# A change to a kernel

A Trainium2 kernel in raw Bass. Each change is traced through the code before it is run; then its result is given, and at the end why.

## The inputs

From the reference program:

~~~python
kernel_name = 'mk_decoder_postln_d2_seqx_r4_5a7e97'
~~~

The reference program's inputs, by name, type and shape:

~~~text
x: float32 [8, 256, 256]
ctx_1024: float32 [8, 256, 256]
L0_attn_in_proj: float32 [256, 64]
L0_attn_out_proj: float32 [64, 256]
L0_attn_frequencies: float32 [64]
L0_attn_decays: float32 [64]
L0_attn_ss_W: float32 [256, 256]
L0_attn_ss_b: float32 [256]
L0_attn_gate_W: float32 [256, 256]
L0_attn_gate_b: float32 [256]
L0_attn_fin_W: float32 [256, 256]
L0_attn_fin_b: float32 [256]
L0_xattn_Wq: float32 [256, 256]
L0_xattn_Wk: float32 [256, 256]
L0_xattn_Wv: float32 [256, 256]
L0_xattn_Wo: float32 [256, 256]
L0_ffn_w_up: float32 [8, 1024, 256]
L0_ffn_w_down: float32 [8, 256, 1024]
L0_ffn_b_up: float32 [8, 1024]
L0_ffn_b_down: float32 [8, 256]
L0_ffn_w_router: float32 [8, 256]
L1_attn_w_qkv: float32 [256, 768]
L1_xattn_Wq: float32 [256, 256]
L1_xattn_bq: float32 [256]
L1_xattn_Wk: float32 [256, 256]
L1_xattn_bk: float32 [256]
L1_xattn_Wv: float32 [256, 256]
L1_xattn_bv: float32 [256]
L1_xattn_Wo: float32 [256, 256]
L1_xattn_bo: float32 [256]
L1_ffn_rw1: float32 [256, 256]
L1_ffn_rb1: float32 [256]
L1_ffn_rw2: float32 [256, 8]
L1_ffn_rb2: float32 [8]
L1_ffn_we1: float32 [8, 256, 1024]
L1_ffn_be1: float32 [8, 1024]
L1_ffn_we2: float32 [8, 1024, 256]
L1_ffn_be2: float32 [8, 256]
~~~

## The kernel

This version passes the check below. Parts that the changes do not touch are left out, as marked.

~~~python
from contextlib import ExitStack
import numpy as np
import concourse.bass as bass
from concourse import mybir
F32 = mybir.dt.float32
BF16 = mybir.dt.bfloat16
I32 = mybir.dt.int32
U32 = mybir.dt.uint32
ALU = mybir.AluOpType
ACT = mybir.ActivationFunctionType
AX = mybir.AxisListType
P = 128
B, S, D = 8, 256, 256
N = B * S
NT = N // P
QT = S // P
KC = D // P
NH, DK = 16, 16
HP = NH // 2
# ... lines 20 to 22 left out
E, U, TOPK = 8, 1024, 2
UC = U // P
# ... lines 25 to 28 left out
STEP = 16
class Core:
    def __init__(self, nc, stack):
        self.nc = nc
        self.stack = stack
# ... lines 34 to 39 left out
    def sb(self, name, shape, dtype=F32):
        return self.stack.enter_context(self.nc.sbuf_tensor(name, shape, dtype))
    def ps(self, name, shape=(P, 512), dtype=F32):
        return self.stack.enter_context(self.nc.psum_tensor(name, list(shape), dtype))
    def sem(self, name):
        self.sems.append(self.nc.alloc_semaphore(name))
        return self.sems[-1]
def fold(ap, n):
    return ap.rearrange("p (n c) -> p n c", n=n)
def spread(ap, n, axis):
    shape = list(ap.shape)
    shape.insert(axis, n)
    return ap.unsqueeze(axis).broadcast_to(shape)
def batch_of(x_all, i):
    step = QT * D // STEP
    return x_all[:, bass.ds(i * step, QT * D)]
# ... lines 56 to 58 left out
def wait_reuse(engine, sem, value):
    if not (isinstance(value, int) and value <= 0):
        engine.wait_ge(sem, value)
def each_batch(engine, body, last=(B - 1) * STEP):
    body(0)
    with engine.Fori(STEP, last + 1, STEP) as i:
        body(i)
class Norm:
# ... lines 67 to 72 left out
        self.summed = core.sem(f"{tag}_summed")
# ... lines 74 to 77 left out
        self.done = core.sem(f"{tag}_done")
        self.carrier = core.sem(f"{tag}_norm_carrier")
    def vector_moments(self, nc, dve, i):
        dve.wait_ge(self.summed, i + STEP)
        for qt in range(QT):
# ... lines 83 to 86 left out
        for qt in range(QT):
            last = nc.vector.bn_aggr(self.moments[:, qt, :], self.stats[:, qt, :])
        last.then_inc(self.moments_ready, STEP)
    def pool_rstd(self, nc, pool, i, minus_half):
        pool.wait_ge(self.moments_ready, i + STEP)
        nc.gpsimd.tensor_scalar(self.var[:, :], self.moments[:, :, 1], EPS, None, ALU.add)\
            .then_inc(self.var_ready, STEP)
        pool.wait_ge(self.var_ready, i + STEP)
        nc.gpsimd.tensor_tensor(self.rstd[:, :], self.var[:, :], minus_half[:, 0:QT], ALU.pow)\
            .then_inc(self.rstd_ready, STEP)
    def vector_scale(self, nc, dve, i, x_all, batch=None):
        dve.wait_ge(self.rstd_ready, i + STEP)
        for qt in range(QT):
            last = nc.vector.tensor_scalar(tile_of(x_all, i if batch is None else batch, qt),
                                           self.y[:, qt, :], self.moments[:, qt, 0:1],
                                           self.rstd[:, qt:qt + 1],
                                           ALU.subtract, ALU.mult)
        last.then_inc(self.done, STEP)
def kernel_spectrum(nc, a, g, mx):
    with ExitStack() as stack:
        core = Core(nc, stack)
# ... lines 108 to 122 left out
        const = core.sb("const", [P, 4 * P + 3 + NH // KC])
# ... lines 124 to 126 left out
        loaded = core.sem("p0_loaded")
# ... lines 128 to 133 left out
        with nc.Block() as block:
            @block.sync
            def _(sp):
                sp.dma_start(mode[:, 0:1], a["decays"]).then_inc(loaded, 16)
                sp.dma_start(mode[:, 1:2], a["frequencies"]).then_inc(loaded, 16)
                sp.dma_start(lag[:, :], a["lag"]).then_inc(loaded, 16)
                sp.dma_start(w_in[:, :], a["in_projT"]).then_inc(loaded, 16)
                sp.dma_start(w_out[:, :], a["out_proj"]).then_inc(loaded, 16)
                mx.load_transforms(sp, a)
                mx.load_weights(sp, a)
# ... lines 144 to 162 left out
            def _(dve):
# ... lines 164 to 191 left out
                nc.vector.tensor_tensor(modes[:, :], wave[:, :], decay_env[:, :], ALU.mult).then_inc(v, 1)
                dve.wait_ge(spec_done, 1)
                half = KC * D
                nc.vector.tensor_copy(mx.spec_re[:, :], re_ps[:, 0:half])
                nc.vector.tensor_copy(mx.spec_re2[:, :], re_ps[:, 0:half])
                nc.vector.tensor_copy(mx.spec_im[:, :], im_ps[:, 0:half]).then_inc(v, 1)
# ... lines 198 to 215 left out
            def _(pool):
                nc.gpsimd.memset(g.minus_half[:, :], -0.5)
                nc.gpsimd.memset(g.minus_one[:, :], -1.0)
                nc.gpsimd.memset(g.ones16[:, :], 1.0)
                nc.gpsimd.memset(g.ones_row[:, :], 1.0)
                pool.wait_ge(g.const_loaded, 16)
                nc.gpsimd.tensor_copy(g.ident[:, :], const[:, 0:P])
                nc.gpsimd.tensor_copy(g.ident16[:, :], const[:, 0:P])
                nc.gpsimd.tensor_copy(g.before16[:, :], const[:, P:2 * P])
                for h in range(2):
                    nc.gpsimd.tensor_copy(g.causal16[:, h, :], const[:, 2 * P:3 * P])
                nc.gpsimd.tensor_copy(g.pair_mask[:, :], const[:, 3 * P:3 * P + 2])
# ... lines 228 to 233 stand in the diff
        xb = core.sb("m_xb", [P, QT, D])
        xT = core.sb("m_xT", [P, KC, S])
        prod = core.sb("m_prod", [P, 4, KC * D])
        yf = core.sb("m_yf", [P, NF, D])
        yT = core.sb("m_yT", [P, KC, S])
        ssT = core.sb("m_ssT", [P, KC, S])
        gateT = core.sb("m_gateT", [P, KC, S])
        mixT = core.sb("m_mixT", [P, KC, S])
        xr = core.sb("m_xr", [P, QT, D])
        norm = Norm(core, "m")
        ps_xT, ps_re, ps_im, ps_gate, ps_y, ps_ss, ps_out = (core.ps(f"m_ps{n}") for n in range(7))
        xb_ready, xT_ps, xT_ready, u_ps, prod_ready, yf_ready = (
            core.sem(f"m_{n}") for n in ("xb_ready", "xT_ps", "xT_ready", "u_ps", "prod_ready", "yf_ready"))
        gate_ps, gate_ready, y_ps, yT_ready, ss_ps, ss_ready, mix_ready, out_ps, xr_ready = (
            core.sem(f"m_{n}") for n in ("gate_ps", "gate_ready", "y_ps", "yT_ready", "ss_ps", "ss_ready",
                                         "mix_ready", "out_ps", "xr_ready"))
        last_base = (B - 1) * STEP
        with nc.Block() as block:
            @block.sync
            def _(sp):
                load_later(sp)
            @block.gpsimd
            def _(pool):
# ... lines 257 to 263 left out
                def back(i):
                    wait_reuse(pool, norm.summed, i)
                    nc.gpsimd.tensor_tensor(xr[:, :, :], fold(batch_of(g.x_all, i), QT),
                                            spread(mx.fin_b[:, :], QT, 1), ALU.add).then_inc(xr_ready, STEP)
                pool.wait_ge(g.x_loaded, 16)
                pool.wait_ge(mx.loaded, mx.loads)
# ... lines 270 to 278 left out
            def _(pe):
                def front(j):
                    pe.wait_ge(xb_ready, j + STEP)
# ... lines 282 to 303 left out
                def inverse(i):
# ... lines 305 to 320 left out
                def project(i):
# ... lines 322 to 342 left out
            def _(act):
                def take(j):
                    act.wait_ge(xT_ps, j + STEP)
                    wait_reuse(act, gate_ps, j)
                    nc.scalar.activation(xT[:, :, :], fold(ps_xT[:, :], KC), ACT.Copy).then_inc(xT_ready, STEP)
# ... lines 348 to 376 left out
            def _(dve):
                def take(j):
                    wait_reuse(dve, u_ps, j)
                    nc.vector.tensor_copy(xb[:, :, :].rearrange("p t c -> p (t c)"), batch_of(g.x_all, j))\
                        .then_inc(xb_ready, STEP)
# ... lines 382 to 395 left out
                def back(i, following=None):
                    dve.wait_ge(out_ps, i + STEP)
                    dve.wait_ge(xr_ready, i + STEP)
                    wait_reuse(dve, norm.done, i)
                    nc.vector.tensor_tensor(norm.y[:, :, :], fold(ps_out[:, :], QT), xr[:, :, :], ALU.add)\
                        .then_inc(norm.summed, STEP)
# ... lines 402 to 406 left out
                dve.wait_ge(mx.loaded, mx.loads)
                take(0)
                spectrum(0)
                take(STEP)
                def batch(i):
                    spectrum(i + STEP)
                    mix(i)
                    back(i, i + 2 * STEP)
                each_batch(dve, batch, last_base - 2 * STEP)
                spectrum(last_base)
                mix(last_base - STEP)
# ... lines 418 to 423 stand in the diff
    HALF = UNITS // KC
    PAIRS = HP // KC
    GROUP = 1 if top else PAIRS
    PROBS = 2 if top else 4
    TURNED = 2 * GROUP
    LAG = 1 if top else 2
    AHEAD = 2 if top else 3
    def unit(u):
        u %= UNITS
        return u // HALF, u // PAIRS % QT, u % PAIRS
    def keys(qt):
        return qt + 1 if causal else QT
    with ExitStack() as stack:
        core = Core(nc, stack)
        xb = core.sb(f"{tag}_xb", [P, QT, D])
        xT = core.sb(f"{tag}_xT", [P, KC, S])
        cT = core.sb(f"{tag}_cT", [P, KC, S]) if cross else xT
        qT = core.sb(f"{tag}_qT", [P, KC, S])
        kz = core.sb(f"{tag}_kz", [P, KC, 2 if top else NH // KC, S])
        val = core.sb(f"{tag}_val", [P, QT, HP * 4 * DK])
# ... lines 444 to 449 left out
        inverse = core.sb(f"{tag}_inverse", [P, PROBS, 2])
        neg_max = core.sb(f"{tag}_neg_max", [P, 4, 2])
        ctxT = core.sb(f"{tag}_ctxT", [P, KC, S])
# ... lines 453 to 460 left out
        carrier = core.sem(f"{tag}_carrier")
        bq_ready = core.sem(f"{tag}_bq_ready")
        norm = Norm(core, tag)
# ... lines 464 to 466 left out
        j_bank = [core.ps(f"{tag}_j{n}") for n in range(2)]
        (xb_ready, cT_loaded, xT_ps, xT_ready, q_ready, qk_ps, k_ready, v_ps, v_ready, s_ps, s_read, max_ready,
         topk_ready, top_step, neg_ready, kept_ready, dropped_ready, subtracted, inverse_ready, p_ready, tp_ps,
         pt_ready, av_ps, ctx_ready, o_ps, residual_ready, val_zeroed, bk_ready) = (
            core.sem(f"{tag}_{n}") for n in (
# ... lines 472 to 475 left out
        last_base = (B - 1) * STEP
        def probT(u):
            if top:
                return turned_weights[:, u % TURNED, :, :, :]
            _, qt, j = unit(u)
# ... lines 481 to 483 left out
        def o_bank(m):
            return o_banks[m][:, 0:S] if len(o_banks) == KC else o_banks[0][:, m * S:(m + 1) * S]
        def batches(engine, body):
            body(0, 0, True, False)
            assert (B - 2) % AHEAD == 0
            with engine.Fori(STEP, last_base - AHEAD * STEP + 1, AHEAD * STEP) as i:
                for n in range(AHEAD):
                    body(i + n * STEP if n else i, (n + 1) % AHEAD, False, False)
            body(last_base, (B - 1) % AHEAD, False, True)
        with nc.Block() as block:
            @block.sync
            def _(sp):
                def load(j):
                    wait_reuse(sp, v_ps, j)
                    b_rows = KC * P // STEP
                    src = a["ctxT"][bass.ds(j * b_rows, KC * P), :]
                    sp.dma_start(cT[:, :, :], src.rearrange("(k p) s -> p k s", p=P)).then_inc(cT_loaded, 16)
# ... lines 501 to 506 left out
            def _(pool):
                def take(j):
                    wait_reuse(pool, xT_ps, j)
                    nc.gpsimd.tensor_copy(xb[:, :, :].rearrange("p t c -> p (t c)"), batch_of(g.x_all, j))\
                        .then_inc(xb_ready, STEP)
                def residual(i):
# ... lines 513 to 538 left out
                def body(i, n, first, last):
# ... lines 540 to 550 left out
            def _(pe):
                def turn_x(j):
                    pe.wait_ge(xb_ready, j + STEP)
                    wait_reuse(pe, v_ready, j)
                    for k in range(KC):
                        for t in range(QT):
                            last = nc.tensor.transpose(j_bank[1][:, k * S + t * P:k * S + (t + 1) * P],
                                                       xb[:, t, k * P:(k + 1) * P], g.ident[:, :])
                    last.then_inc(xT_ps, STEP)
# ... lines 560 to 575 left out
                def project_v(j, m, t):
# ... lines 577 to 588 left out
                def score(i, n, u):
                    m, qt, j = unit(u)
# ... lines 591 to 595 left out
                    seen = keys(qt) * P
                    out = fold(s_bank(n, u)[:, :], 2)[:, :, 0:seen]
                    if top:
                        rows = slice(32 * j, 32 * j + 32)
                        moving = kz[rows, m, :, 0:seen]
                    else:
                        rows = slice(0, P)
# ... lines 603 to 700 left out
                def take_x(j):
                    act.wait_ge(xT_ps, j + STEP)
                    wait_reuse(act, v_ps, j)
                    nc.scalar.activation(xT[:, :, :], fold(j_bank[1][:, :], KC), ACT.Copy)\
                        .then_inc(xT_ready, STEP)
# ... lines 706 to 775 left out
                def context(i, m):
                    act.wait_ge(av_ps, i + (m + 1) * HALF)
                    if m == 0:
                        wait_reuse(act, o_ps, i)
                    nc.scalar.activation(ctxT[:, m, :], o_bank(m), ACT.Copy).then_inc(ctx_ready, HALF)
# ... lines 781 to 822 left out
                def maxima(i, n, u):
                    seen = keys(unit(u)[1]) * P
                    dve.wait_ge(s_ps, i + u + 1)
                    nc.vector.tensor_reduce(neg_max[:, u % 4, :], fold(s_bank(n, u)[:, :], 2)[:, :, 0:seen],
                                            AX.X, ALU.max, negate=True).then_inc(max_ready, 1)
# ... lines 828 to 859 left out
                def add(i):
                    dve.wait_ge(o_ps, i + STEP)
                    dve.wait_ge(residual_ready, i + STEP)
                    nc.vector.tensor_tensor(norm.y[:, :, :], fold(j_bank[0][:, :], QT), norm.y[:, :, :], ALU.add)\
                        .then_inc(norm.summed, STEP)
# ... lines 865 to 899 left out
        core = Core(nc, stack)
        xb = core.sb(f"{tag}_xb", [P, 2, QT, D])
        xT = core.sb(f"{tag}_xT", [P, 2, KC, S])
# ... lines 903 to 905 left out
        xb_ready, xT_ps, xT_ready, hid_ps, hid_ready, logit_ps, logit_ready, x_stored = (
            core.sem(f"{tag}_{n}") for n in ("xb_ready", "xT_ps", "xT_ready", "hid_ps", "hid_ready", "logit_ps",
                                             "logit_ready", "x_stored"))
        with nc.Block() as block:
            @block.sync
            def _(sp):
                w.load(sp)
                sp.dma_start(x_rows.rearrange("(t p) c -> p t c", p=P), fold(g.x_all[:, :], NT))\
                    .then_inc(x_stored, 16)
                sp.dma_start(r.bias_up[:, :], w.b_up.broadcast_to([P, E * U])).then_inc(r.bias_loaded, 16)
                sp.wait_ge(x_stored, 16)
# ... lines 917 to 988 left out
                def take(i, s):
                    wait_reuse(dve, xT_ps, i - STEP)
                    nc.vector.tensor_copy(xb[:, s, :, :].rearrange("p t c -> p (t c)"), batch_of(g.x_all, i))\
                        .then_inc(xb_ready, STEP)
# ... lines 993 to 1018 left out
        core = Core(nc, stack)
        top8 = core.sb(f"{tag}_top8", [P, NT, 8])
        index = core.sb(f"{tag}_index", [P, NT, 8], U32)
# ... lines 1022 to 1027 left out
        tiles = core.sb(f"{tag}_tiles", [P, 6, E])
# ... lines 1029 to 1033 left out
        at = core.sb(f"{tag}_at", [P, 3, TOPK * NT])
# ... lines 1035 to 1040 left out
        v, exp_ready, count_ps, hot_ready, placed_ready, token_ps = (
            core.sem(f"{tag}_{n}") for n in ("vector_step", "exp_ready", "count_ps", "hot_ready",
                                             "placed_ready", "token_ps"))
# ... lines 1044 to 1056 left out
            def _(act):
                act.wait_ge(v, 2)
                nc.scalar.activation(gap[:, 1, :], gap[:, 0, :], ACT.Exp).then_inc(exp_ready, 1)
# ... lines 1060 to 1156 left out
def expert_phase(nc, g, tag, r, b_down, x_rows, ys, func):
    with ExitStack() as stack:
        core = Core(nc, stack)
        xg = core.sb(f"{tag}_xg", [P, D])
        xgT = core.sb(f"{tag}_xgT", [P, KC, P])
        index = core.sb(f"{tag}_index", [P, 1], U32)
# ... lines 1163 to 1166 left out
        raw = core.sb(f"{tag}_raw", [P, U])
# ... lines 1168 to 1174 left out
        carrier, index_ready, raw_ready = (core.sem(f"{tag}_{n}") for n in ("carrier", "index_ready",
                                                                            "raw_ready"))
# ... lines 1177 to 1179 left out
        CH = U // 512
        last_tile = ROUTED - 1
        with nc.Block() as block:
# ... lines 1183 to 1213 left out
            def _(sp):
                sp.dma_start(bias_down[:, :], b_down.broadcast_to([P, E * D])).then_inc(bias_down_loaded, 16)
            @block.tensor
            def _(pe):
                def take(j):
                    pe.wait_ge(xg_loaded, (j + 1) * 16)
                    wait_reuse(pe, xgT_ready, j)
                    for k in range(KC):
                        last = nc.tensor.transpose(x_bank[:, k * P:(k + 1) * P], xg[:, k * P:(k + 1) * P],
                                                   g.ident[:, :])
                    last.then_inc(xgT_ps, 1)
# ... lines 1225 to 1279 left out
            def _(dve):
                def take(j):
                    dve.wait_ge(xgT_ps, j + 1)
                    wait_reuse(dve, up_ps, j * CH)
                    nc.vector.tensor_copy(xgT[:, :, :], fold(x_bank[:, 0:KC * P], KC)).then_inc(xgT_ready, 1)
                def turned(j):
                    for c in range(CH):
# ... lines 1287 to 1289 left out
                        half = UC // CH
# ... lines 1291 to 1325 left out
def combine_phase(nc, g, tag, r, ys, twice, out):
    with ExitStack() as stack:
        core = Core(nc, stack)
        rows = core.sb(f"{tag}_rows", [P, 2, TOPK, QT, D])
# ... lines 1330 to 1333 left out
        loaded = [core.sem(f"{tag}_loaded{n}") for n in range(2)]
        stored = core.sem(f"{tag}_stored")
        per_batch = TOPK * 16
        with nc.Block() as block:
            @block.scalar
            def _(act):
                def load(j, s):
                    wait_reuse(act, norms[s].summed, (j - s * STEP) // 2)
                    for k in range(TOPK):
                        act.dma_start(rows[:, s, k, :, :], ys[bass.ds(j * (S // STEP) + k * N, S), :]
                                      .rearrange("(t p) c -> p t c", p=P)).then_inc(loaded[s], 16)
# ... lines 1345 to 1350 left out
            def _(pool):
                with pool.Fori(0, B // 2 * STEP, STEP) as half:
                    for norm in norms:
                        norm.pool_rstd(nc, pool, half, g.minus_half)
            @block.vector
            def _(dve):
                def weigh(p, s):
                    i, half, norm = p + s * STEP, p // 2, norms[s]
# ... lines 1359 to 1388 left out
            def _(sp):
                if out is not None:
                    def store(p):
                        for s in range(2):
                            sp.wait_ge(norms[s].done, p // 2 + STEP)
                            sp.dma_start(out[bass.ds((p + s * STEP) * (S // STEP), S), :]
                                         .rearrange("(t p) c -> p t c", p=P),
                                         fold(batch_of(g.x_all, p + s * STEP), QT)).then_inc(stored, 16)
# ... lines 1397 to 1399 left out
                    sp.wait_ge(stored, B * 16)
class Weights:
    def __init__(self, core, a, tag, mats=(), cols=(), rows=(), narrow=()):
        self.loaded = core.sem(f"{tag}_loaded")
        self.parts = []
        tiles = {}
# ... lines 1406 to 1415 left out
        self.loads = 16 * len(self.parts)
        self.wq, self.wk, self.wv, self.wo = (tiles.get(name) for name in ("wq", "wk", "wv", "wo"))
        self.bq, self.bk, self.bv, self.bo = (tiles.get(name) for name in ("bq", "bk", "bv", "bo"))
        self.router, self.rw1, self.rb1, self.rb2 = (tiles.get(name) for name in ("router", "rw1", "rb1", "rb2"))
    def load(self, queue):
        for tile, source in self.parts:
            queue.dma_start(tile, source).then_inc(self.loaded, 16)
class Routing:
    def __init__(self, core, layer):
# ... lines 1425 to 1428 left out
        self.tokens = core.sb(f"{tag}_tokens", [P, ROUTED], U32)
        self.results = core.sb(f"{tag}_results", [P, ROUTED], U32)
        self.bias_up = core.sb(f"{tag}_bias_up", [P, E * U])
        self.logits = core.sb(f"{tag}_logits", [P, NT, E])
        self.bias_loaded = core.sem(f"{tag}_bias_loaded")
class Shared:
    def __init__(self, nc, core, a):
        self.nc, self.a = nc, a
        self.x_all = core.sb("x_all", [P, NT * D])
        self.w_up = core.sb("w_up", [P, E * KC * U])
        self.w_down = core.sb("w_down", [P, E * UC * D])
        self.ident = core.sb("ident", [P, P])
        self.ident16 = core.sb("ident16", [P, P], BF16)
# ... lines 1442 to 1447 stand in the diff
        self.row = core.sb("row", [P, 1])
        self.minus_half = core.sb("minus_half", [P, QT])
        self.ones_row = core.sb("ones_row", [1, P])
        self.minus_one = core.sb("minus_one", [P, 2])
        self.x_loaded = core.sem("x_loaded")
        self.const_loaded = core.sem("const_loaded")
        self.experts_loaded = core.sem("experts_loaded")
    def load_experts(self, queue, up, down):
        for e in range(E):
            queue.dma_start(fold(self.w_up[:, e * KC * U:(e + 1) * KC * U], KC),
                            up[e].rearrange("(k p) u -> p k u", p=P)).then_inc(self.experts_loaded, 16)
            queue.dma_start(fold(self.w_down[:, e * UC * D:(e + 1) * UC * D], UC),
                            down[e].rearrange("(n p) c -> p n c", p=P)).then_inc(self.experts_loaded, 16)
class Mixer:
    def __init__(self, core):
# ... lines 1463 to 1473 left out
        self.dft_loaded = core.sem("dft_loaded")
        self.loaded = core.sem("mixer_loaded")
        self.loads = 7 * 16
# ... lines 1477 to 1479 left out
    def load_transforms(self, queue, a):
        queue.dma_start(fold(self.idft[:, :], NF), a["idft"].rearrange("(t p) f -> p t f", p=P))\
            .then_inc(self.loaded, 16)
    def load_weights(self, queue, a):
        for tile, name, n in ((self.gate_w, "gate_wT", KC), (self.ss_w, "ss_wT", KC), (self.fin_w, "fin_wT", KC)):
            queue.dma_start(fold(tile[:, :], n), a[name].rearrange("(t p) f -> p t f", p=P))\
                .then_inc(self.loaded, 16)
        queue.dma_start(self.ss_b[:, :], a["ss_b"]).then_inc(self.loaded, 16)
        queue.dma_start(self.gate_b[:, :], a["gate_b"]).then_inc(self.loaded, 16)
        queue.dma_start(self.fin_b[:, :], a["fin_b"].broadcast_to([P, D])).then_inc(self.loaded, 16)
def decoder(nc, a, out):
    x_rows = [nc.dram_tensor(f"x_rows{n}", (N, D), F32) for n in range(2)]
    ys = [nc.dram_tensor(f"ys{n}", (TOPK * N + P, D), F32) for n in range(2)]
    with ExitStack() as stack:
        core = Core(nc, stack)
        g = Shared(nc, core, a)
        with ExitStack() as first:
            w0 = Weights(Core(nc, first), a, "c0", mats=(("wq", "L0_wqT"), ("wk", "L0_wkT"),
                                                         ("wv", "L0_wvT"), ("wo", "L0_woT")))
            with ExitStack() as early:
                mx = Mixer(Core(nc, early))
                def load_later(sp):
                    w0.load(sp)
# ... lines 1503 to 1517 stand in the diff
                         cols=(("bq", "L1_bq"), ("bk", "L1_bk")), rows=(("bv", "L1_bv"), ("bo", "L1_bo")))
            attention_phase(nc, a, g, "c1", wc, cross=True, causal=False, top=True,
                            project=True, scale=DK ** -0.5, load_own=True)
        experts(nc, a, g, 1, x_rows[1], ys[1], out)
def experts(nc, a, g, layer, x_rows, ys, out):
    with ExitStack() as stack:
        core = Core(nc, stack)
        r = Routing(core, layer)
        if layer == 0:
            w = Weights(core, a, "t0", narrow=(("router", "L0_router"),))
# ... lines 1528 to 1536 left out
def _laid_out(i):
# ... lines 1538 to 1550 left out
    const = np.zeros((P, 4 * P + 3 + NH // KC), np.float32)
# ... lines 1552 to 1598 left out
~~~

## The check

Each version is built for the chip and then run in the instruction-level simulator with its race detector on. The run must end, and the outputs must be finite and agree with the reference within bounds. A version can fail by a data race, a semaphore race, a deadlock, NaN or inf, wrong values, a read of memory that it has not written, or a refusal by the build. The simulator fills memory that was never written with NaN and refuses most reads of bytes that still belong to an earlier tile.

## Change 1, to the kernel above

~~~diff
--- before.py
+++ after.py
@@ -228,6 +228,9 @@
                 nc.gpsimd.tensor_copy(g.head_mask[:, :], const[:, 3 * P + 2:3 * P + 2 + NH // KC])
                 nc.gpsimd.tensor_copy(g.iota[:, :], const[:, 3 * P + 2 + NH // KC:-1])
                 nc.gpsimd.tensor_copy(g.row[:, :], const[:, 4 * P + 2 + NH // KC:])
+                for h in range(2):
+                    nc.gpsimd.tensor_scalar(g.causalT16[:, h, :], const[:, 3 * P + 2 + NH // KC:-1],
+                                            const[:, 4 * P + 2 + NH // KC:], -1e30, ALU.is_lt, ALU.mult)
 def mixer_phase(nc, a, g, mx, load_later):
     with ExitStack() as stack:
         core = Core(nc, stack)
@@ -418,6 +421,425 @@
                 back(last_base - STEP)
                 mix(last_base)
                 back(last_base)
+def twin_attention(nc, a, g, tag, w, *, cross, causal, project, scale, load_own=False, prefetch=None):
+    PAIRS = 4
+    HALF = 2 * PAIRS
+    WIDE = 2 * DK
+    ORDER = ("s0", "t0", "t1", "s1")
+    BANKS = ((0, 1, 2, 3), (4, 5, 0, 1), (2, 3, 4, 5), (0, 1, 2, 3),
+             (4, 5, 0, 1), (2, 3, 4, 5), (0, 1, 2, 3), (0, 1, 4, 5))
+    def first_key(qt):
+        return (qt + 1) * P if causal else S
+    def first_query(kt):
+        return kt * P if causal else 0
+    with ExitStack() as stack:
+        core = Core(nc, stack)
+        xb = core.sb(f"{tag}_xb", [P, QT, D])
+        xT = core.sb(f"{tag}_xT", [P, KC, S])
+        cT = core.sb(f"{tag}_cT", [P, KC, S]) if cross else xT
+        both = core.sb(f"{tag}_both", [P, KC, 2, S])
+        alone = core.sb(f"{tag}_alone", [P, KC, 2, 2, S])
+        val = core.sb(f"{tag}_val", [P, QT, NH * WIDE])
+        probT = core.sb(f"{tag}_probT", [P, QT, PAIRS, 2, S])
+        neg_max = core.sb(f"{tag}_neg_max", [P, KC, 2 * QT, PAIRS])
+        left = core.sb(f"{tag}_left", [P, 2, 2 * QT, PAIRS])
+        pieces = core.sb(f"{tag}_pieces", [P, 2 * QT, P], BF16)
+        maxT = core.sb(f"{tag}_maxT", [P, 2, S], BF16)
+        raw = core.sb(f"{tag}_raw", [P, QT * S])
+        inverse = core.sb(f"{tag}_inverse", [P, KC, NH])
+        ctx = core.sb(f"{tag}_ctx", [P, QT, D])
+        ctxT = core.sb(f"{tag}_ctxT", [P, KC, S]) if project else None
+        norm = Norm(core, tag)
+        banks = [core.ps(f"{tag}_b{n}") for n in range(6)]
+        o_bank = core.ps(f"{tag}_o")
+        j_bank = core.ps(f"{tag}_j")
+        (xb_ready, cT_loaded, xT_ps, xT_ready, qk_ps, qk_ready, v_ps, v_ready, s_ps, max_ready, split, pieces_ready,
+         max_ps, maxT_ready, t_ps, exp_ready, av_ps, raw_ready, token_ps, inverse_ready, ctx_ready, ct_ps,
+         ctxT_ready, tail_ps, filled) = (
+            core.sem(f"{tag}_{n}") for n in (
+                "xb_ready", "cT_loaded", "xT_ps", "xT_ready", "qk_ps", "qk_ready", "v_ps", "v_ready", "s_ps",
+                "max_ready", "split", "pieces_ready", "max_ps", "maxT_ready", "t_ps", "exp_ready", "av_ps",
+                "raw_ready", "token_ps", "inverse_ready", "ctx_ready", "ct_ps", "ctxT_ready", "tail_ps", "filled"))
+        last_base = (B - 1) * STEP
+        def earlier(i, m):
+            return (i, 0) if m else (i - STEP, 1)
+        def batches(engine, body):
+            body(0, 0, False)
+            body(STEP, 1, False)
+            with engine.Fori(2 * STEP, last_base - STEP + 1, STEP) as i:
+                body(i, 2, False)
+            body(last_base, 2, True)
+        with nc.Block() as block:
+            @block.sync
+            def _(sp):
+                def load(j):
+                    wait_reuse(sp, v_ps, j)
+                    b_rows = KC * P // STEP
+                    src = a["ctxT"][bass.ds(j * b_rows, KC * P), :]
+                    sp.dma_start(cT[:, :, :], src.rearrange("(k p) s -> p k s", p=P)).then_inc(cT_loaded, 16)
+                if cross:
+                    each_batch(sp, load)
+                if prefetch is not None:
+                    sp.wait_ge(w.loaded, w.loads)
+                    prefetch(sp)
+            @block.gpsimd
+            def _(pool):
+                def take(j):
+                    wait_reuse(pool, xT_ps, j)
+                    nc.gpsimd.tensor_copy(xb[:, :, :].rearrange("p t c -> p (t c)"), batch_of(g.x_all, j))\
+                        .then_inc(xb_ready, STEP)
+                def split_maxima(i, m):
+                    base = i + m * HALF
+                    pool.wait_ge(max_ready, base + HALF)
+                    wait_reuse(pool, max_ps, base)
+                    nc.gpsimd.tensor_copy(pieces[:, :, 0:P:32], neg_max[:, m, :, :]).then_inc(split, 2)
+                    pool.wait_ge(split, base + 2)
+                    nc.gpsimd.tensor_tensor(left[:, 0, :, :], neg_max[:, m, :, :], pieces[:, :, 0:P:32],
+                                            ALU.subtract).then_inc(split, 2)
+                    pool.wait_ge(split, base + 4)
+                    nc.gpsimd.tensor_copy(pieces[:, :, 1:P:32], left[:, 0, :, :]).then_inc(split, 2)
+                    pool.wait_ge(split, base + 6)
+                    nc.gpsimd.tensor_tensor(left[:, 1, :, :], left[:, 0, :, :], pieces[:, :, 1:P:32],
+                                            ALU.subtract).then_inc(split, 2)
+                    pool.wait_ge(split, base + 8)
+                    nc.gpsimd.tensor_copy(pieces[:, :, 2:P:32], left[:, 1, :, :]).then_inc(pieces_ready, HALF)
+                def residual(i):
+                    pool.wait_ge(ctx_ready, i + STEP)
+                    wait_reuse(pool, norm.done, i)
+                    nc.gpsimd.tensor_tensor(norm.y[:, :, :], ctx[:, :, :], fold(batch_of(g.x_all, i), QT), ALU.add)\
+                        .then_inc(norm.summed, STEP)
+                take(0)
+                nc.gpsimd.memset(pieces[:, :, :], 0.0).then_inc(filled, 1)
+                nc.gpsimd.memset(val[:, :, :], 1.0).then_inc(filled, 1)
+                pool.wait_ge(filled, 2)
+                def body(i, age, last):
+                    if not last:
+                        take(i + STEP)
+                    if project and age > 1:
+                        norm.pool_rstd(nc, pool, i - 2 * STEP, g.minus_half)
+                    split_maxima(i, 0)
+                    if not project and age > 0:
+                        residual(i - STEP)
+                    split_maxima(i, 1)
+                    if not project and age > 0:
+                        norm.pool_rstd(nc, pool, i - STEP, g.minus_half)
+                batches(pool, body)
+                if project:
+                    norm.pool_rstd(nc, pool, last_base - STEP, g.minus_half)
+                else:
+                    residual(last_base)
+                norm.pool_rstd(nc, pool, last_base, g.minus_half)
+            @block.tensor
+            def _(pe):
+                def turn_x(j):
+                    pe.wait_ge(xb_ready, j + STEP)
+                    for k in range(KC):
+                        for t in range(QT):
+                            last = nc.tensor.transpose(j_bank[:, k * S + t * P:k * S + (t + 1) * P],
+                                                       xb[:, t, k * P:(k + 1) * P], g.ident[:, :])
+                    last.then_inc(xT_ps, STEP)
+                def project_qk(j, m):
+                    for k in range(KC):
+                        nc.tensor.matmul(j_bank[:, 0:S], w.wq[:, k * D + m * P:k * D + (m + 1) * P],
+                                         xT[:, k, :], start=k == 0, stop=k == KC - 1)
+                    for k in range(KC):
+                        last = nc.tensor.matmul(j_bank[:, S:2 * S], w.wk[:, k * D + m * P:k * D + (m + 1) * P],
+                                                cT[:, k, :], start=k == 0, stop=k == KC - 1)
+                    last.then_inc(qk_ps, HALF)
+                def project_v(j):
+                    for t in range(QT):
+                        for k in range(KC):
+                            last = nc.tensor.matmul(j_bank[:, t * D:(t + 1) * D], cT[:, k, t * P:(t + 1) * P],
+                                                    w.wv[:, k * D:(k + 1) * D], start=k == 0, stop=k == KC - 1)
+                    last.then_inc(v_ps, STEP)
+                def bank_free(i, m, name, j):
+                    at = m * 4 + ORDER.index(name)
+                    absent = {0: (1, 2), B * STEP: (0,)}.get(i, ()) if isinstance(i, int) else ()
+                    n = at - 1
+                    while n in absent or BANKS[at][j] not in BANKS[n % 8]:
+                        n -= 1
+                    user, member = ORDER[n % 4], BANKS[n % 8].index(BANKS[at][j])
+                    base, half = (i if n >= 0 else i - STEP), n % 8 // 4
+                    if user[0] == "s":
+                        wait_reuse(pe, max_ready, base + half * HALF + int(user[1]) * PAIRS + member + 1)
+                    else:
+                        base, half = earlier(base, half)
+                        wait_reuse(pe, exp_ready, base + half * HALF + int(user[1]) * PAIRS + member + 1)
+                    return banks[BANKS[at][j]]
+                def score(i, m, qt):
+                    seen = first_key(qt)
+                    if qt == 0:
+                        pe.wait_ge(qk_ready, i + (m + 1) * HALF)
+                    used = []
+                    for j in range(PAIRS):
+                        rows = slice(32 * j, 32 * j + 32)
+                        used.append(fold(bank_free(i, m, f"s{qt}", j)[:, :], 2))
+                        last = nc.tensor.matmul(used[j][:, :, 0:seen], both[rows, m, 0, qt * P:(qt + 1) * P],
+                                                alone[rows, m, :, 1, 0:seen], start=True, stop=not causal)
+                        if not causal:
+                            last.then_inc(s_ps, 1)
+                    if causal:
+                        for j in range(PAIRS):
+                            nc.tensor.matmul(used[j][:, :, qt * P:(qt + 1) * P], g.ident16[:, :],
+                                             g.causal16[:, :, :], start=False, stop=True).then_inc(s_ps, 1)
+                def turn_maxima(i, m):
+                    pe.wait_ge(pieces_ready, i + (m + 1) * HALF)
+                    for c in range(2 * QT):
+                        last = nc.tensor.matmul(j_bank[:, c * P:(c + 1) * P], pieces[:, c, :], g.ident16[:, :],
+                                                start=True, stop=True)
+                    last.then_inc(max_ps, HALF)
+                def mirror(i, m, kt, at):
+                    seen = first_query(kt)
+                    used = []
+                    for j in range(PAIRS):
+                        rows = slice(32 * j, 32 * j + 32)
+                        used.append(fold(bank_free(at[0], at[1], f"t{kt}", j)[:, :], 2))
+                        nc.tensor.matmul(used[j][:, :, seen:S], both[rows, m, 1, kt * P:(kt + 1) * P],
+                                         alone[rows, m, :, 0, seen:S], start=True, stop=False)
+                    if causal:
+                        for j in range(PAIRS):
+                            nc.tensor.matmul(used[j][:, :, kt * P:(kt + 1) * P], g.ident16[:, :],
+                                             g.causalT16[:, :, :], start=False, stop=False)
+                    if kt == 0:
+                        pe.wait_ge(maxT_ready, i + (m + 1) * HALF)
+                    for j in range(PAIRS):
+                        rows = slice(32 * j, 32 * j + 32)
+                        nc.tensor.matmul(used[j][:, :, seen:S], g.ones16[rows, :], maxT[rows, :, seen:S],
+                                         start=False, stop=True).then_inc(t_ps, 1)
+                def gather(i, m):
+                    pe.wait_ge(v_ready, i + STEP)
+                    wait_reuse(pe, raw_ready, i + m * HALF)
+                    pe.wait_ge(exp_ready, i + (m + 1) * HALF)
+                    regions = ((0, P, 1), (P, S, 2)) if causal else ((0, S, QT),)
+                    for t in range(2):
+                        for begin, end, tiles in regions:
+                            for kt in range(tiles):
+                                for hh in range(4):
+                                    head = m * HALF + t * 4 + hh
+                                    last = nc.tensor.matmul(
+                                        o_bank[32 * hh:32 * hh + 32, t * S + begin:t * S + end],
+                                        val[:, kt, head * WIDE:(head + 1) * WIDE],
+                                        probT[:, kt, 2 * t + hh // 2, hh % 2, begin:end],
+                                        start=kt == 0, stop=kt == tiles - 1)
+                    last.then_inc(av_ps, HALF)
+                def to_tokens(i, m):
+                    pe.wait_ge(raw_ready, i + (m + 1) * HALF)
+                    for qt in range(QT):
+                        for t in range(2):
+                            c = (qt * 2 + t) * P
+                            last = nc.tensor.transpose(j_bank[:, c:c + P],
+                                                       raw[:, t * S + qt * P:t * S + (qt + 1) * P], g.ident[:, :])
+                    last.then_inc(token_ps, HALF)
+                def turn_context(i):
+                    pe.wait_ge(ctx_ready, i + STEP)
+                    for k in range(KC):
+                        for t in range(QT):
+                            last = nc.tensor.transpose(j_bank[:, k * S + t * P:k * S + (t + 1) * P],
+                                                       ctx[:, t, k * P:(k + 1) * P], g.ident[:, :])
+                    last.then_inc(ct_ps, STEP)
+                def tail(i):
+                    pe.wait_ge(ctxT_ready, i + STEP)
+                    for qt in range(QT):
+                        for k in range(KC):
+                            last = nc.tensor.matmul(j_bank[:, qt * D:(qt + 1) * D], ctxT[:, k, qt * P:(qt + 1) * P],
+                                                    w.wo[:, k * D:(k + 1) * D], start=k == 0, stop=k == KC - 1)
+                    last.then_inc(tail_ps, STEP)
+                turn_x(0)
+                pe.wait_ge(w.loaded, w.loads)
+                if cross:
+                    pe.wait_ge(cT_loaded, STEP)
+                pe.wait_ge(xT_ready, STEP)
+                project_qk(0, 0)
+                pe.wait_ge(filled, 2)
+                def body(i, age, last):
+                    score(i, 0, 0)
+                    if age > 0:
+                        if project and age > 1:
+                            pe.wait_ge(ctxT_ready, i - STEP)
+                        to_tokens(i - STEP, 0)
+                        pe.wait_ge(ctx_ready, i - STEP + HALF)
+                        turn_maxima(i - STEP, 1)
+                        mirror(i - STEP, 1, 0, (i, 0))
+                        if project and age > 1:
+                            tail(i - 2 * STEP)
+                        mirror(i - STEP, 1, 1, (i, 0))
+                    if project and age > 1:
+                        pe.wait_ge(norm.summed, i - STEP)
+                    project_qk(i, 1)
+                    score(i, 0, 1)
+                    if age > 0:
+                        gather(i - STEP, 1)
+                    pe.wait_ge(qk_ready, i + STEP)
+                    project_v(i)
+                    score(i, 1, 0)
+                    pe.wait_ge(v_ready, i + STEP)
+                    if age > 0:
+                        to_tokens(i - STEP, 1)
+                        pe.wait_ge(ctx_ready, i)
+                    turn_maxima(i, 0)
+                    mirror(i, 0, 0, (i, 1))
+                    if not last:
+                        turn_x(i + STEP)
+                    mirror(i, 0, 1, (i, 1))
+                    if not last:
+                        if cross:
+                            pe.wait_ge(cT_loaded, i + 2 * STEP)
+                        pe.wait_ge(xT_ready, i + 2 * STEP)
+                        project_qk(i + STEP, 0)
+                    score(i, 1, 1)
+                    gather(i, 0)
+                    if project and age > 0:
+                        if not last:
+                            pe.wait_ge(qk_ready, i + STEP + HALF)
+                        turn_context(i - STEP)
+                batches(pe, body)
+                if project:
+                    pe.wait_ge(ctxT_ready, last_base)
+                to_tokens(last_base, 0)
+                pe.wait_ge(ctx_ready, last_base + HALF)
+                turn_maxima(last_base, 1)
+                mirror(last_base, 1, 0, (B * STEP, 0))
+                if project:
+                    tail(last_base - STEP)
+                mirror(last_base, 1, 1, (B * STEP, 0))
+                gather(last_base, 1)
+                if project:
+                    pe.wait_ge(norm.summed, last_base)
+                to_tokens(last_base, 1)
+                if project:
+                    turn_context(last_base)
+                    tail(last_base)
+            @block.scalar
+            def _(act):
+                if load_own:
+                    w.load(act)
+                def queries_keys(j, m):
+                    act.wait_ge(qk_ps, j + (m + 1) * HALF)
+                    wait_reuse(act, t_ps, j + (m + 1) * HALF - STEP)
+                    nc.scalar.activation(both[:, m, :, :], fold(j_bank[:, :], 2), ACT.Copy)
+                    for h in range(2):
+                        last = nc.scalar.activation(alone[:, m, h, :, :], fold(j_bank[:, :], 2), ACT.Copy,
+                                                    scale=g.pair_mask[:, h:h + 1])
+                    last.then_inc(qk_ready, HALF)
+                def maxima(i, m):
+                    act.wait_ge(max_ps, i + (m + 1) * HALF)
+                    wait_reuse(act, t_ps, i + m * HALF)
+                    nc.scalar.activation(maxT[:, :, :], fold(j_bank[:, :], 2), ACT.Copy).then_inc(maxT_ready, HALF)
+                def exponentials(i, m, kt, at):
+                    seen = first_query(kt)
+                    wait_reuse(act, av_ps, i + m * HALF)
+                    for j in range(PAIRS):
+                        act.wait_ge(t_ps, i + m * HALF + kt * PAIRS + j + 1)
+                        src = fold(banks[BANKS[at * 4 + ORDER.index(f"t{kt}")][j]][:, :], 2)
+                        nc.scalar.activation(probT[:, kt, j, :, seen:S], src[:, :, seen:S], ACT.Exp, scale=scale)\
+                            .then_inc(exp_ready, 1)
+                def raw_context(i, m):
+                    act.wait_ge(av_ps, i + (m + 1) * HALF)
+                    wait_reuse(act, token_ps, i + m * HALF)
+                    nc.scalar.activation(raw[:, :], o_bank[:, :], ACT.Copy).then_inc(raw_ready, HALF)
+                queries_keys(0, 0)
+                def body(i, age, last):
+                    for m in range(KC):
+                        if m or age > 0:
+                            b, half = earlier(i, m)
+                            maxima(b, half)
+                            exponentials(b, half, 0, m)
+                            exponentials(b, half, 1, m)
+                        if m == 0:
+                            queries_keys(i, 1)
+                        elif not last:
+                            queries_keys(i + STEP, 0)
+                        if m or age > 0:
+                            raw_context(b, half)
+                batches(act, body)
+                maxima(last_base, 1)
+                exponentials(last_base, 1, 0, 0)
+                exponentials(last_base, 1, 1, 0)
+                raw_context(last_base, 1)
+            @block.vector
+            def _(dve):
+                def maximum(i, m, qt, j):
+                    seen = first_key(qt)
+                    dve.wait_ge(s_ps, i + m * HALF + qt * PAIRS + j + 1)
+                    if qt == 0 and j == 0:
+                        wait_reuse(dve, pieces_ready, i + (m + 1) * HALF - STEP)
+                    src = fold(banks[BANKS[m * 4 + ORDER.index(f"s{qt}")][j]][:, :], 2)
+                    nc.vector.tensor_reduce(neg_max[:, m, qt:2 * QT:QT, j], src[:, :, 0:seen],
+                                            AX.X, ALU.max, negate=True).then_inc(max_ready, 1)
+                def take_x(j):
+                    dve.wait_ge(xT_ps, j + STEP)
+                    wait_reuse(dve, v_ps, j)
+                    nc.vector.tensor_copy(xT[:, :, :], fold(j_bank[:, :], KC)).then_inc(xT_ready, STEP)
+                def values(j):
+                    dve.wait_ge(v_ps, j + STEP)
+                    wait_reuse(dve, av_ps, j)
+                    nc.vector.tensor_copy(val[:, :, :].rearrange("p t (n c) -> p t n c", c=WIDE)[:, :, :, 0:DK],
+                                          j_bank[:, :].rearrange("p (t n c) -> p t n c", t=QT, c=DK))\
+                        .then_inc(v_ready, STEP)
+                def normalize(i, m):
+                    dve.wait_ge(token_ps, i + (m + 1) * HALF)
+                    tokens = j_bank[:, :].rearrange("p (n c) -> p n c", c=WIDE)
+                    nc.vector.reciprocal(inverse[:, m, :], tokens[:, :, DK]).then_inc(inverse_ready, HALF)
+                    dve.wait_ge(inverse_ready, i + (m + 1) * HALF)
+                    wait_reuse(dve, ct_ps if project else norm.summed, i)
+                    nc.vector.tensor_tensor(
+                        ctx[:, :, m * P:(m + 1) * P].rearrange("p t (n c) -> p t n c", c=DK),
+                        j_bank[:, :].rearrange("p (t n c) -> p t n c", t=QT, c=WIDE)[:, :, :, 0:DK],
+                        spread(fold(inverse[:, m, :], QT), DK, 3), ALU.mult).then_inc(ctx_ready, HALF)
+                def context(i):
+                    dve.wait_ge(ct_ps, i + STEP)
+                    wait_reuse(dve, tail_ps, i)
+                    nc.vector.tensor_copy(ctxT[:, :, :], fold(j_bank[:, :], KC)).then_inc(ctxT_ready, STEP)
+                def add(i):
+                    dve.wait_ge(tail_ps, i + STEP)
+                    wait_reuse(dve, norm.done, i)
+                    nc.vector.tensor_tensor(norm.y[:, :, :], fold(j_bank[:, :], QT), fold(batch_of(g.x_all, i), QT),
+                                            ALU.add).then_inc(norm.summed, STEP)
+                dve.wait_ge(filled, 2)
+                take_x(0)
+                def body(i, age, last):
+                    maximum(i, 0, 0, 0)
+                    if age > 0:
+                        normalize(i - STEP, 0)
+                    for j in range(1, PAIRS):
+                        maximum(i, 0, 0, j)
+                    if age > 1:
+                        if project:
+                            add(i - 2 * STEP)
+                            norm.vector_moments(nc, dve, i - 2 * STEP)
+                        else:
+                            norm.vector_scale(nc, dve, i - 2 * STEP, g.x_all)
+                    for j in range(PAIRS):
+                        maximum(i, 0, 1, j)
+                    values(i)
+                    maximum(i, 1, 0, 0)
+                    if age > 0:
+                        normalize(i - STEP, 1)
+                    for j in range(1, PAIRS):
+                        maximum(i, 1, 0, j)
+                    if not last:
+                        take_x(i + STEP)
+                    if project and age > 1:
+                        norm.vector_scale(nc, dve, i - 2 * STEP, g.x_all)
+                    for j in range(PAIRS):
+                        maximum(i, 1, 1, j)
+                    if age > 0:
+                        if project:
+                            context(i - STEP)
+                        else:
+                            norm.vector_moments(nc, dve, i - STEP)
+                batches(dve, body)
+                normalize(last_base, 0)
+                if project:
+                    add(last_base - STEP)
+                    norm.vector_moments(nc, dve, last_base - STEP)
+                norm.vector_scale(nc, dve, last_base - STEP, g.x_all)
+                normalize(last_base, 1)
+                if project:
+                    context(last_base)
+                    add(last_base)
+                norm.vector_moments(nc, dve, last_base)
+                norm.vector_scale(nc, dve, last_base, g.x_all)
 def attention_phase(nc, a, g, tag, w, *, cross, causal, top, project, scale,
                     load_own=False, prefetch=None):
     UNITS = QT * HP
@@ -1442,6 +1864,7 @@
         self.before16 = core.sb("before16", [P, P], BF16)
         self.ones16 = core.sb("ones16", [P, P], BF16)
         self.causal16 = core.sb("causal16", [P, 2, P], BF16)
+        self.causalT16 = core.sb("causalT16", [P, 2, P], BF16)
         self.pair_mask = core.sb("pair_mask", [P, 2])
         self.head_mask = core.sb("head_mask", [P, NH // KC])
         self.iota = core.sb("iota", [P, P])
@@ -1503,15 +1926,14 @@
                     g.load_experts(sp, a["L0_up"], a["L0_down"])
                 kernel_spectrum(nc, a, g, mx)
                 mixer_phase(nc, a, g, mx, load_later)
-            attention_phase(nc, a, g, "c0", w0, cross=True, causal=True, top=False, project=True,
-                            scale=DK ** -0.5)
+            twin_attention(nc, a, g, "c0", w0, cross=True, causal=True, project=True, scale=DK ** -0.5)
         experts(nc, a, g, 0, x_rows[0], ys[0], out)
         with ExitStack() as second:
             ws = Weights(Core(nc, second), a, "s1", mats=(("wq", "L1_wq"), ("wk", "L1_wk"), ("wv", "L1_wv")))
             def prefetch(sp):
                 g.load_experts(sp, a["L1_up"], a["L1_down"])
-            attention_phase(nc, a, g, "s1", ws, cross=False, causal=False, top=False, project=False,
-                            scale=D ** -0.5, load_own=True, prefetch=prefetch)
+            twin_attention(nc, a, g, "s1", ws, cross=False, causal=False, project=False,
+                           scale=D ** -0.5, load_own=True, prefetch=prefetch)
         with ExitStack() as third:
             wc = Weights(Core(nc, third), a, "c1", mats=(("wq", "L1_wqT"), ("wk", "L1_wkT"),
                                                          ("wv", "L1_wvT"), ("wo", "L1_woT")),
~~~

### Trace

1. Inventory in diff order.
 - Spectrum Pool block: two `tensor_scalar` writes to `g.causalT16[:, h, :]`, from `const`.
 - New `twin_attention`: SBUF tiles, six `banks` plus `o_bank` and `j_bank`, 25 semaphores, five engine programs.
 - `Shared`: new `causalT16` [P, 2, P] BF16.
 - `decoder`: phases c0 (causal, cross, project) and s1 (neither) call the new function. c1 stays.

2. Mask. `const` has 4·128+3+8 = 523 columns. `3*P+2+8:-1` is 394:522, 128 columns, and `4*P+2+8:` is the one column 522. These are the slices copied to `g.iota` and `g.row`, after `pool.wait_ge(g.const_loaded, 16)`. With iota as column and row as partition, `is_lt` then `mult` gives -1e30 where query < key. In `mirror` the output partition is the key, so this is the right triangle. The constant's fill is left out; the names agree.

3. Space.
 - PSUM: 6+1+1 = 8 banks, all of it.
 - SBUF shared: 16384+65536+65536 = 147456, plus small tiles of 512+3·256+4·512+about 60 = 3388.
 - w0: 4·2048 = 8192.
 - Phase: xb, xT, cT 6144; both 4096; alone 8192; val 4096; probT 16384; neg_max and left 256; pieces and maxT 2048; raw 2048; inverse 128; ctx and ctxT 4096; norm about 2208. Sum 49696.
 - Total 208732. The Trainium skill's SBUF page leaves about 208 KiB usable. About 4 KB remains, enough for padding of small tiles.

4. Shapes and heads. Score: queries `both[rows,m,0]` against `alone[rows,m,:,1]`, 2·256 columns at most. Pair j, half h is head 8m+2j+h. `gather` uses head 8m+4t+hh with probT pair 2t+hh//2, half hh%2: the same head. `to_tokens` puts (qt, t, hh) at 32-column slots; `tokens[:, :, DK]` is a ones column of `val`, the sum. `normalize` views are [P,2,8,16] throughout, with one PSUM input. `raw` is filled whole before transposing.

5. Maxima path. `neg_max[:, m, qt:2*QT:QT, j]` gives c = h·2+qt; turned, column c·128 = h·256+qt·128, matching `maxT` [P,2,S]. Pieces at rows 32j, 32j+1, 32j+2 are three bf16 parts of the negative maximum; other rows are zero from the memset awaited with `filled` 2. `ones16[rows,:]` adds them. Each Pool step waits on `split` base+2, +4, +6, +8, so no Q7 hazard remains. Reuse of `pieces` waits `max_ps` ≥ base.

6. Do start flags destroy an open group? In `gather`, causal region (128,256): kt=0 starts for four quadrants, then kt=1 adds in each. Clearing is per bank and quadrant, so hh groups stay independent, and the next start in a quadrant follows a closed group. In `mirror`, four j use four banks, and only the first matmul starts. Row tiles of different j never share a bank while open. The K=128 mask matmul covers tile j's own rows and follows it.

7. Bank rotation. PE order per body is slots 0..7: s0, t0, t1, s1, s0, t0, t1, s1, as in `ORDER`. At i=0, slots 1 and 2 are absent. Trip i=16, slot 0: bank 0 was in slot 7, waits `max_ready` 0+8+4+0+1 = 13; bank 2 was in slot 6, waits `exp_ready` 0+4+2+1 = 7. Slot 1: bank 4 waits max 15, bank 0 waits max 17. Slot 2: bank 4 is t0's member 0, earlier(16,0) = (0,1), so exp 9. Slot 3: bank 0 exp 11, bank 2 exp 13. Slot 4: bank 4 exp 15, bank 0 max 21. Slot 5: bank 4 max 25. Slot 7: bank 4 waits exp 16+2+1 = 19. Readers use the same table. Epilogue at (128,0): t0's bank 4 skips absent slot 0 and waits max 112+8+4+2+1 = 127; t1's bank 2 reaches slot 6 and waits exp 119. All name the last user.

8. Is `j_bank` ever overwritten early? Batch 0: turn_x, `xT_ready` 16, project_qk(0,0), `qk_ready` 8 in `score`, project_qk(0,1), `qk_ready` 16, project_v, `v_ready` 16, turn_maxima(0,0), `maxT_ready` 8 in `mirror`, turn_x(16), `xT_ready` 32, project_qk(16,0). Middle body i=32, project: `qk_ready` 40 precedes turn_context(0) in the trip before; `ctxT_ready` 16, to_tokens(16,0), `ctx_ready` 24, turn_maxima, `maxT_ready` 32, tail(0), `norm.summed` 16, project_qk(32,1). Every successor has its consumer's wait. At i=112 there is no turn_x, so turn_context(96) finds the bank free after `maxT_ready`; then `ctxT_ready` 112, and tail(96) is closed by `norm.summed` 112.

9. Other reuse. `both`/`alone`: queries_keys(j,m) waits `t_ps` j+8(m+1)-16, the preceding batch's mirrors; that batch's scores of the half precede them on PE, whose matmuls complete in program order. `neg_max`: `pieces_ready` of the same half, previous batch. `maxT`: `t_ps` ≥ i+8m. `probT`: `av_ps`. `val`: `av_ps` ≥ j, all gathers of the earlier batch. `raw`: `token_ps`; `o_bank`: `raw_ready`. `xT`, `cT`: `v_ps`. `ctx`: `ct_ps` or `norm.summed`. `norm.y`: `norm.done`. `cT_loaded` has one DMA in flight at a time, since load(j) waits `v_ps` ≥ j.

10. Can the interleaving lock? Body 16, DVE: maximum(16,0,0,0), then normalize(0,0) on `token_ps` 8. PE issues score and to_tokens(0,0) before any bank needing max 18, so it moves. Project, body 32: Pool holds at moments of batch 0; these need tail(0), which needs turn_maxima(16,1), whose pieces Pool made in body 16. Pool then continues to split(32,0). DVE's add(0) precedes maximum(32,0,1), and PE waits `summed` before that score: consistent. ACT serves queries_keys(i+16,0) before raw_context(i,0), and PE projects before gather(i,0).

11. s1 chain: residual(i-16) waits `ctx_ready` i, produced before the maxima that split(i,1) needs. moments(i-16) ends DVE's body, Pool's rstd ends its own, and the scale comes one body later. After the loop batches 96 and 112 are scaled, each once. In c0, rstd runs 0..80 in bodies, then 96 and 112; adds and scales match.

12. Never-written reads: causal kt=1 writes and reads only 128:256, and region (0,128) uses kt=0 alone. Score qt=0 reads 0:128. Nothing is unfilled. The vector moment lines of `Norm` are left out, and the same class served before.

13. Weighing: no fault was met. The riskiest access is the shared `j_bank`, chiefly tail(i-32) followed by project_qk(i,1), closed by `pe.wait_ge(norm.summed, i - STEP)`. Remaining doubt lies in the narrow SBUF margin and unseen builder rules. The version is expected to pass.

Verdict before the run: it passes the check (chance of passing: 86 in 100).

### Result

The version passed the check. It also gave the right result on a Trainium2 chip.

## Why change 1 passed

A near version failed with a data race:

~~~text
PsumBankConflict: PSUM bank conflict (core 0): DVE READ(c0_b0) and the earlier PE WRITE(c0_b0) both use PSUM bank 0, partitions 0-31, and nothing orders them: the earlier instruction is PE instruction #291 and engine DVE is only synchronized with PE instructions through #279.
Prior Instruction I-808 :  PE Matmult out=[dt.float32@c0_b0_set+128:[[512, 128], [256, 2], [1, 128]]] in=[dt.bfloat16@causal16_set:[[256, 128], [1, 256]], dt.bfloat16@ident16_set:[[128, 128], [1, 128]]] start_tensor_calc=False stop_tensor_calc=True tile_size=(128, 128) tile_position=(0, 0)  update:S[c0_s_ps]++1
[cut]
~~~

From that version to this one (the hunks that bear on the fault; 5 others are left out):

~~~diff
--- before.py
+++ after.py
@@ -555,6 +555,7 @@
                 def bank_free(i, m, name, j):
                     at = m * 4 + ORDER.index(name)
+                    absent = {0: (1, 2), B * STEP: (0,)}.get(i, ()) if isinstance(i, int) else ()
                     n = at - 1
-                    while BANKS[at][j] not in BANKS[n % 8]:
+                    while n in absent or BANKS[at][j] not in BANKS[n % 8]:
                         n -= 1
                     user, member = ORDER[n % 4], BANKS[n % 8].index(BANKS[at][j])
~~~

The tightest place is the first reuse of a score bank in batch 0. `body(0, 0, False)` runs no mirrors of an earlier batch, so slots 1 and 2 of `BANKS` do not exist in it. For `s1`, m = 0, j = 0, bank 0, `while n in absent or ...` steps over n = 2 and n = 1. It stops at slot 0, where `s0` is member 0, and waits `max_ready` ≥ 1.

Without `absent`, the search stops at slot 1, a mirror that never ran. Its wait is `exp_ready` ≥ -16+8+0+2+1 = -5, which `wait_reuse` drops. PE then writes `s1` into bank 0 while DVE may still reduce `s0`.

The message fits this. The DVE read is likely `maximum(0, 0, 0, 0)`, synchronized through #279, the first `s0` mask matmul. Three more masks, four matmuls of `project_qk(0, 1)`, four `s1` scores and the first `s1` mask make 12, giving #291, whose output starts at +128 and reads `causal16`.

The rule is the skill's PSUM page and the message: two engines on one bank and quadrant must be ordered. Different columns do not help. The new `gather` grouping has no run of its own.

The trace in hindsight. The forecast was right. Step 7 decided it: it notes that slots 1 and 2 are absent at i = 0, and its printed waits recount correctly. It works no batch 0 wait, though. Among those the near version lacked is `max_ready` ≥ 1 for slot 3, bank 0. Step 13 named `j_bank` as the riskiest instead.

Step 11 is false in "produced before the maxima that split(i,1) needs": `maximum(i, 1, 0, 0)` is issued before `normalize(i - STEP, 1)`, and the other seven follow. The order still holds no cycle.

Step 3's total of 208732 recounts, using an estimate for `Norm`; the build settles the space doubt. Step 2 rests on the unprinted fill of `const`, step 12 on unprinted `Norm` lines; both passed.

To carry over. When a wait is computed by searching a rotation table for a bank's last user, work the first and last batches by hand, where some table entries never run, and check that a non-positive wait value really means a first use.
